# A change to a kernel

A Trainium2 kernel in raw Bass. Each change is traced through the code before it is run; then its result is given, and at the end why.

## The inputs

From the reference program:

~~~python
kernel_name = 'mk_gnn_preln_d2_gnn_r32_72d554'
~~~

The reference program's inputs, by name, type and shape:

~~~text
x: float32 [3125, 256]
src: int32 [53125]
dst: int32 [53125]
edge_attr_64: float32 [53125, 64]
L0_gnn_W1: float32 [64, 256]
L0_gnn_b1: float32 [256]
L0_gnn_W2: float32 [256, 256]
L0_gnn_b2: float32 [256]
L0_gnn_U1: float32 [512, 256]
L0_gnn_c1: float32 [256]
L0_gnn_U2: float32 [256, 256]
L0_gnn_c2: float32 [256]
L1_gnn_W_in: float32 [256, 256]
L1_gnn_b_in: float32 [256]
L1_gnn_W_out: float32 [256, 256]
L1_gnn_b_out: float32 [256]
~~~

## The kernel

This version passes the check below. Parts that the changes do not touch are left out, as marked.

~~~python
import concourse.bass as bass
from concourse import mybir
from contextlib import ExitStack
FP32 = mybir.dt.float32
FP16 = mybir.dt.float16
BF16 = mybir.dt.bfloat16
I32 = mybir.dt.int32
U32 = mybir.dt.uint32
ALU = mybir.AluOpType
ACT = mybir.ActivationFunctionType
AX = mybir.AxisListType
N_NODES = 3125
N_EDGES = 53125
D = 256
R = 64
P = 125
NT = N_NODES // P
EC = N_EDGES // P
NSTEPS = 6
# ... lines 20 to 27 left out
NW = TG * GW
CHK = 114
SLOT = 25
NCH = EC // SLOT
Q = 25
NPATCH = N_NODES // Q
PPB = P // Q
PW = 4
KEYS = NT * Q
MAGIC = 1.5 * 2.0 ** 23
# ... lines 38 to 43 stand in the diff
        self.eng, self.sem, self.n = eng, sem, 0
    def __call__(self, ins):
        self.n += 1
        ins.then_inc(self.sem, 1)
        self.eng.wait_ge(self.sem, self.n)
def prepare(nc, t, x, src, dst, h_dram):
    with ExitStack() as ctx:
        sb = lambda n, s, d: ctx.enter_context(nc.sbuf_tensor(n, s, d))
        sem = lambda n: ctx.enter_context(nc.semaphore(n))
# ... lines 53 to 59 left out
        after = sb("after", [CHK, (N_EDGES - 1) // CHK], I32)
# ... lines 61 to 63 left out
        bucket_h = sb("bucket_h", [P, EC], FP16)
        hot = sb("hot", [P, NT, EC], FP16)
        pick = sb("pick", [P, 2 * NT - 1], FP16)
# ... lines 67 to 71 left out
        made, chain, var_ready, std_ready, norm_ready, h_ready, h_out = (
            sem(n) for n in ("made", "prep_chain", "var_ready", "std_ready", "norm_ready", "h_ready", "h_out"))
        ids_in, next_in, hot_made, histogram, falls_ready, groups_ready, ends_set, passed_ready, rows_set = (
            sem(n) for n in ("ids_in", "next_in", "hot_made", "histogram", "falls_ready", "groups_ready", "ends_set",
                             "passed_ready", "rows_set"))
        XC = 5
        x_in = [sem(f"x_in{c}") for c in range(NT // XC)]
        block = ctx.enter_context(nc.Block())
        @block.sync
        def _(sp):
            sp.dma_start(t.dst_i[:, :], dst.rearrange("(p c) -> p c", p=P)).then_inc(ids_in, 16)
            sp.dma_start(here[:, :], dst[0:N_EDGES - 1].rearrange("(p c) -> p c", p=CHK)).then_inc(next_in, 16)
            sp.dma_start(after[:, :], dst[1:N_EDGES].rearrange("(p c) -> p c", p=CHK)).then_inc(next_in, 16)
            x_v = x.rearrange("(n p) d -> p n d", p=P)
            for c in range(NT // XC):
                sp.dma_start(xs[:, c * XC:(c + 1) * XC, :], x_v[:, c * XC:(c + 1) * XC, :]).then_inc(x_in[c], 16)
            h_v = h_dram.rearrange("(n p) d -> p n d", p=P)
            for c in range(NT // XC):
                sp.wait_ge(h_ready, c + 1)
                sp.dma_start(h_v[:, c * XC:(c + 1) * XC, :], hs[:, c * XC:(c + 1) * XC, :]).then_inc(h_out, 16)
            sp.wait_ge(h_out, 16 * (NT // XC))
# ... lines 93 to 111 left out
        def _(pe):
            pe.wait_ge(made, 10)
            for b in range(NT):
                pe.wait_ge(hot_made, b + 2)
                last = nc.tensor.matmul(ps_hot[0:NT, 0:EC], pick[:, NT - 1 - b:2 * NT - 1 - b], hot[:, b, :],
                                        start=(b == 0), stop=(b == NT - 1))
            last.then_inc(histogram, 1)
            pe.wait_ge(falls_ready, 1)
            nc.tensor.matmul(ps[:, 8:9], t.ones[0:CHK, :], falls[:, :], start=True, stop=True)
            pe.wait_ge(groups_ready, 1)
            nc.tensor.matmul(ps[:, 0:1], t.before[0:NT, :], groups, start=True, stop=True).then_inc(ends_set, 1)
            pe.wait_ge(passed_ready, 1)
            nc.tensor.matmul(ps_row[:, 0:2 * NG], t.ones[0:NT - 1, :], passed[0:NT - 1, :, :].rearrange("p a g -> p (a g)"),
                             start=True, stop=True).then_inc(rows_set, 1)
        @block.scalar
        def _(act):
            act.wait_ge(var_ready, 1)
            nc.scalar.activation(rstd[:, :], nmr[:, :], ACT.Sqrt).then_inc(std_ready, 1)
            act.wait_ge(norm_ready, 1)
            for n in range(NT):
                last = nc.scalar.activation(hs[:, n, :], xs[:, n, :], ACT.Relu, bias=nmr[:, n:n + 1],
                                            scale=rstd[:, n:n + 1])
                if n % XC == XC - 1:
                    last.then_inc(h_ready, 1)
        @block.vector
        def _(dve):
            link = Link(dve, chain)
# ... lines 139 to 145 left out
            link(v.tensor_scalar(bucket[:, :], t.dst_f[:, :], -float(P // 2), 1.0 / P, ALU.add, ALU.mult))
# ... lines 147 to 164 left out
            v.scalar_tensor_tensor(out=nmr[:, :], in0=mv[:, :, 0], scalar=-1.0, in1=rstd[:, :],
                                   op0=ALU.mult, op1=ALU.mult).then_inc(norm_ready, 1)
# ... lines 167 to 170 left out
            v.tensor_scalar(groups, groups, MAGIC, None, ALU.subtract).then_inc(groups_ready, 1)
# ... lines 172 to 175 left out
            v.tensor_scalar(passed[:, 1, :], t.cols[0:NT, 0:NG], end, spare, ALU.is_ge, ALU.mult).then_inc(passed_ready, 1)
# ... lines 177 to 186 left out
def edge_sort(nc, t, src, attr, in_order):
    with ExitStack() as ctx:
        sb = lambda n, s, d: ctx.enter_context(nc.sbuf_tensor(n, s, d))
        sem = lambda n: ctx.enter_context(nc.semaphore(n))
# ... lines 191 to 205 left out
        ids_in, chain, filled, passed, counted, totals = (
            sem("s_" + n) for n in ("ids_in", "chain", "filled", "passed", "counted", "totals"))
        attr_in = [sem("attr_in0"), sem("attr_in1")]
        scattered = [sem("scattered0"), sem("scattered1")]
# ... lines 210 to 212 left out
        block = ctx.enter_context(nc.Block())
        @block.sync
        def _(sp):
            def load(c, q, turn):
                if turn is not None:
                    sp.wait_ge(scattered[q], turn * SENT)
                sp.dma_start(attrs[:, q, :, :], attr_v[:, c, :, :]).then_inc(attr_in[q], 16)
            with sp.If(sp.value_load(t.unsorted[0:1, 0:1], min_val=0, max_val=N_EDGES) > 0):
                sp.dma_start(src_i[:, :], src.rearrange("(p c) -> p c", p=P)).then_inc(ids_in, 16)
                load(0, 0, None)
                load(1, 1, None)
                with sp.Fori(1, HALVES) as k:
                    load(2 * k, 0, k)
                    load(2 * k + 1, 1, k)
                load(NCH - 1, 0, HALVES)
        @block.gpsimd
        def _(pool):
            pool.memset(t.gate_cell[:, :], 0.0).then_inc(passed, 1)
            def scatter(q, turn):
# ... lines 232 to 234 left out
                for s in range(SLOT):
                    at = slot_pos[:, q, s:s + 1].bitcast(U32)
# ... lines 237 to 248 left out
        def _(pe):
            with pe.If(pe.value_load(t.unsorted[0:1, 0:1], min_val=0, max_val=N_EDGES) > 0):
                pe.wait_ge(counted, 1)
                nc.tensor.matmul(ps[:, 0:NPATCH], t.before[0:P, :], cnt[:, :], start=True, stop=True)
                nc.tensor.matmul(ps[:, 128:128 + NPATCH], t.ones[0:P, :], cnt[:, :], start=True, stop=True).then_inc(totals, 1)
        @block.vector
        def _(dve):
# ... lines 256 to 263 left out
            with dve.If(dve.value_load(t.unsorted[0:1, 0:1], min_val=0, max_val=N_EDGES) > 0):
# ... lines 265 to 277 left out
                dve.sem_inc(counted, 1)
# ... lines 279 to 284 left out
                with dve.Fori(0, NPATCH) as b:
# ... lines 286 to 289 left out
                    v.tensor_tensor(hot[:, :], hot[:, :], rank[:, :], ALU.mult).then_inc(chain, 1)
# ... lines 291 to 306 left out
def need(eng, sem, value):
    if not isinstance(value, int) or value > 0:
        eng.wait_ge(sem, value)
# ... lines 310 to 322 left out
def split_row(nc, link, t, parts, row, work):
    v = nc.vector
    hi, rest = work[:, 0, :], work[:, 1, :]
    acc = work[:, 2, :]
# ... lines 327 to 332 left out
    link(v.scalar_tensor_tensor(out=acc, in0=hi, scalar=t.ident[0:3, 1:2], in1=acc, op0=ALU.mult, op1=ALU.add))
    link(v.tensor_tensor(rest, rest, hi, ALU.subtract))
    link(v.scalar_tensor_tensor(out=acc, in0=rest, scalar=t.ident[0:3, 2:3], in1=acc, op0=ALU.mult, op1=ALU.add))
    link(v.tensor_copy(parts[:, :], acc))
def edge_messages(nc, t, x, h_dram, src, dst, attr, in_order, W1, b1, W2, b2):
    with ExitStack() as ctx:
        sb = lambda n, s, d: ctx.enter_context(nc.sbuf_tensor(n, s, d))
        pb = lambda n, s: ctx.enter_context(nc.psum_tensor(n, s, FP32))
        sem = lambda n: ctx.enter_context(nc.semaphore(n))
# ... lines 342 to 347 left out
        at = sb("attr_tile", [128, 2, NW, R], FP32)
# ... lines 349 to 366 left out
        (w_in, b_split, chain, turned, copied, up_done, sig_ready, hid_ready, gate_done,
         gate_ready, msg_ready, high_ready, low_ready, ids_ready, hot_ready, sum_done, sum_added, passed) = (sem("m_" + n) for n in names)
        rec_in = [sem("rec_in0"), sem("rec_in1")]
        ids_chain, w1_clear, xh_in = sem("ids_chain"), sem("w1_clear"), sem("xh_in")
        hg_in = [sem("hg_in0"), sem("hg_in1")]
        DEPTH = 4
        LOADS = 3 * TG * 16
        block = ctx.enter_context(nc.Block())
# ... lines 375 to 421 left out
        def _(pe):
            pe.wait_ge(w_in, 7 * 16)
            pe.wait_ge(b_split, 1)
            def step(back):
# ... lines 426 to 453 left out
                if g is not None:
                    pe.wait_ge(high_ready, g.n + 1)
                    pe.wait_ge(low_ready, g.n + 1)
# ... lines 457 to 466 left out
        def _(act):
            act.wait_ge(w_in, 7 * 16)
            def step(back):
                g = back(3)
                if g is not None:
                    act.wait_ge(msg_ready, g.n + 1)
                    need(act, sum_done, (g.n - 1) * TG)
                    nc.scalar.mul(msg_hi[:, g.slot, :, 0:D], msg[:, :, :], MSG_SCALE).then_inc(high_ready, 1)
# ... lines 475 to 497 left out
        def _(dve):
# ... lines 499 to 505 left out
            dve.sem_inc(b_split, 1)
            def step(back):
                g = back(0)
                if g is not None:
# ... lines 510 to 514 left out
                    v.tensor_tensor(local, ids[:, g.slot, 1, :, :], of_group(t.bucket_node), ALU.subtract).then_inc(ids_chain, 1)
# ... lines 516 to 519 left out
                    v.scalar_tensor_tensor(out=local, in0=skip[:, g.slot, :, :], scalar=-float(4 * N_NODES), in1=local,
                                           op0=ALU.mult, op1=ALU.add).then_inc(ids_ready, 1)
# ... lines 522 to 530 left out
                if g is not None:
                    dve.wait_ge(high_ready, g.n + 1)
                    v.scalar_tensor_tensor(out=msg_lo[:, g.slot, :, :], in0=msg[:, :, :], scalar=MSG_SCALE,
                                           in1=msg_hi[:, g.slot, :, 0:D], op0=ALU.mult, op1=ALU.subtract).then_inc(low_ready, 1)
                g = back(2)
                if g is not None:
# ... lines 537 to 540 left out
                    v.tensor_tensor(msg[:, :, :], gate[:, :, :], hg[:, g.slot, :, :], ALU.mult).then_inc(msg_ready, 1)
# ... lines 542 to 556 left out
def node_update(nc, t, x1_dram, src, dst, in_order, U1, c1, U2, c2):
    with ExitStack() as ctx:
        sb = lambda n, s, d: ctx.enter_context(nc.sbuf_tensor(n, s, d))
        pb = lambda n, s: ctx.enter_context(nc.psum_tensor(n, s, FP32))
        sem = lambda n: ctx.enter_context(nc.semaphore(n))
# ... lines 562 to 576 left out
        (w_in, b_split, chain, sums_set, turned, copied, up_done, sig_ready, hid_ready,
         down_done, base_ready, x1_ready, stats_ready) = (sem("u_" + n) for n in names)
        stored = sem("x1_stored")
        DEPTH = 2
        block = ctx.enter_context(nc.Block())
        @block.sync
        def _(sp):
            sp.dma_start(u1[:, :, :], U1.rearrange("(m p) n -> p m n", p=128)).then_inc(w_in, 16)
            sp.dma_start(u2[:, :, :], U2.rearrange("(m p) n -> p m n", p=128)).then_inc(w_in, 16)
            sp.dma_start(c1c[:, :], c1.rearrange("(m p) -> p m", p=128), allow_slow_non_contiguous=True).then_inc(w_in, 16)
            for r in range(3):
                sp.dma_start(c2r[r:r + 1, :], c2.rearrange("(o n) -> o n", o=1)).then_inc(w_in, 16)
            load_patches(sp, t, (0, SHARE[0]), src, dst, in_order, t.patches_in)
            sp.wait_ge(x1_ready, NT)
            sp.dma_start(x1_dram.rearrange("(n p) d -> p n d", p=P), t.x1[:, :, :]).then_inc(stored, 16)
            sp.wait_ge(stored, 16)
        @block.gpsimd
        def _(pool):
            def step(back):
                g = back(0)
                if g is not None:
                    need(pool, turned, g.n - 1)
                    pool.tensor_copy(cat[:, g.slot, 0, :], t.h[:, bass.ds(g.n, 1), :].rearrange("p o d -> p (o d)")).then_inc(sums_set, 1)
                    pool.tensor_copy(cat[:, g.slot, 1, :], t.sums[:, bass.ds(g.n, 1), 0:D].rearrange("p o d -> p (o d)")).then_inc(sums_set, 1)
            pipeline(pool, NT, DEPTH, step)
# ... lines 602 to 650 left out
        def _(dve):
# ... lines 652 to 655 left out
            dve.sem_inc(b_split, 1)
# ... lines 657 to 682 left out
def node_input(nc, t, y_dram, src, dst, in_order, Win, bin_):
    with ExitStack() as ctx:
        sb = lambda n, s, d: ctx.enter_context(nc.sbuf_tensor(n, s, d))
        pb = lambda n, s: ctx.enter_context(nc.psum_tensor(n, s, FP32))
        sem = lambda n: ctx.enter_context(nc.semaphore(n))
# ... lines 688 to 704 left out
        (w_in, b_split, chain, var_ready, std_ready, norm_ready, h_ready, turned_, copied, in_done,
         sig_ready, y_ready, chunk_done, max_ready, max_all, stored) = (sem("i_" + n) for n in names)
        DEPTH = 1
        block = ctx.enter_context(nc.Block())
        @block.sync
        def _(sp):
            sp.dma_start(wi[:, :, :], Win.rearrange("(m p) n -> p m n", p=128)).then_inc(w_in, 16)
            for r in range(3):
                sp.dma_start(bir[r:r + 1, :], bin_.rearrange("(o n) -> o n", o=1)).then_inc(w_in, 16)
            load_patches(sp, t, (SHARE[0], SHARE[1]), src, dst, in_order, t.patches_in)
        @block.gpsimd
        def _(pool):
            pool.memset(big[:, :], 0.0).then_inc(max_all, 1)
            load_patches(pool, t, (SHARE[1], SHARE[2]), src, dst, in_order, t.patches_in_too)
            pool.wait_ge(max_ready, 1)
            pool.partition_all_reduce(big[:, 1:2], big[:, 0:1], 128, bass.bass_isa.ReduceOp.max).then_inc(max_all, 1)
            pool.wait_ge(max_all, 2)
        @block.tensor
        def _(pe):
            def step(back):
                g = back(0)
                if g is not None:
                    pe.wait_ge(h_ready, g.n + 1)
                    need(pe, copied, g.n)
                    turn_chunk(nc, psT, h2[:, g.slot, :, :], t.ident).then_inc(turned_, 1)
                g = back(1)
                if g is not None:
                    if isinstance(g.n, int) and g.n == 0:
                        pe.wait_ge(w_in, 4 * 16)
                        pe.wait_ge(b_split, 1)
                    pe.wait_ge(copied, g.n + 1)
                    need(pe, y_ready, g.n)
                    multiply_chunk(nc, psY, hT[:, g.slot, :], wi, t.ones_h, bip).then_inc(in_done, 1)
            pipeline(pe, NCHUNK, DEPTH, step)
        @block.scalar
        def _(act):
# ... lines 741 to 743 left out
            def step(back):
                g = back(0)
                if g is not None:
                    need(act, turned_, g.n - 1)
                    for n in range(CH):
                        at = bass.ds(g.n * CH + n, 1)
                        last = nc.scalar.activation(h2[:, g.slot, n, :], t.x1[:, at, :].rearrange("p o d -> p (o d)"), ACT.Relu,
                                                    bias=nmr[:, at], scale=rstd[:, at])
# ... lines 752 to 760 left out
                if g is not None:
                    act.wait_ge(y_ready, g.n + 1)
                    act.dma_start(y_v[:, bass.ds(g.n * CH, CH), :], y[:, bass.ds(g.n * CH, CH), :]).then_inc(stored, 16)
            y_v = y_dram.rearrange("(n p) d -> p n d", p=P)
            pipeline(act, NCHUNK, DEPTH + 1, step)
            act.wait_ge(stored, 16 * NCHUNK)
        @block.vector
        def _(dve):
            link = Link(dve, chain)
# ... lines 770 to 776 left out
            v.scalar_tensor_tensor(out=nmr[:, :], in0=mv[:, :, 0], scalar=-1.0, in1=rstd[:, :],
                                   op0=ALU.mult, op1=ALU.mult).then_inc(norm_ready, 1)
            dve.wait_ge(w_in, 4 * 16)
            split_row(nc, link, t, bip, bir, biw)
            dve.sem_inc(b_split, 1)
            def step(back):
# ... lines 783 to 790 left out
                if g is not None:
                    dve.wait_ge(sig_ready, g.n + 1)
                    of_chunk = y[:, bass.ds(g.n * CH, CH), :]
                    for (of, gate), (_, to) in zip(products(psY, sg[:, :, :]), products(psY, of_chunk)):
                        last = v.tensor_tensor(to, of, gate, ALU.mult)
# ... lines 796 to 798 left out
            pipeline(dve, NCHUNK, DEPTH, step)
            dve.wait_ge(chunk_done, NCHUNK)
# ... lines 801 to 806 left out
            link(v.tensor_scalar(t.scale[:, 0:1].bitcast(I32), bits(2), -1.0, float((254 + 13) << 23), ALU.mult, ALU.add))
            link(v.tensor_scalar(t.scale[:, 1:2].bitcast(I32), bits(2), float(13 << 23), None, ALU.subtract))
def load_patches(eng, t, patches, src, dst, in_order, loaded):
    def load(src, dst):
        with eng.Fori(*patches) as n:
            row = eng.value_load(t.patch_row[0:1, bass.ds(n, 1)], min_val=0, max_val=N_EDGES - PW * WIN)
            for k, a in enumerate((src, dst)):
                eng.dma_start(t.patch_ids[:, k, bass.ds(n * PW, PW)],
                              a[bass.ds(row, PW * WIN)].rearrange("(p j) -> p j", j=PW)).then_inc(loaded, 16)
    with eng.If(eng.value_load(t.unsorted[0:1, 0:1], min_val=0, max_val=N_EDGES) > 0):
        load(in_order[0], in_order[1])
# ... lines 818 to 824 stand in the diff
        NE = NPATCH * PW
        source = sb("source", [128, NE], FP32)
        first_i = sb("first_i", [128, NPATCH, PW], I32)
# ... lines 828 to 834 stand in the diff
        KH = (NT + 1) // 2
        ps = [ctx.enter_context(nc.psum_tensor(f"ps_count{i}", [128, 2, 512], FP32)) for i in range(2)]
        chain, made, part_ready, key_ready, window_done, taken = (
# ... lines 838 to 849 stand in the diff
                g = back(0)
                if g is None:
                    return
                pe.wait_ge(part_ready, g.n + 1)
                need(pe, taken, g.n - 1)
                for j in range(PW):
                    pe.wait_ge(key_ready, g.n * PW + j + 1)
                    for h in range(2):
                        k0, k1 = tiles(h)
                        last = nc.tensor.matmul(ps[g.slot][:, h, 0:(k1 - k0) * Q], hot_part[:, g.slot, j, :],
                                                hot_key[:, g.slot, j, k0 * Q:k1 * Q], start=(j == 0), stop=(j == PW - 1))
                last.then_inc(window_done, 1)
            pipeline(pe, NPATCH, 0, step)
        @block.scalar
        def _(act):
            def take(b, c, slot):
                act.wait_ge(window_done, b * PPB + (c + 1))
                bucket = t.counts[0:P, bass.ds(b * N_NODES, N_NODES)].rearrange("p (k j) -> p k j", k=NT)
                for h in range(2):
                    k0, k1 = tiles(h)
                    last = nc.scalar.copy(bucket[:, k0:k1, c * Q:(c + 1) * Q],
                                          ps[slot][0:P, h, 0:(k1 - k0) * Q].rearrange("p (k j) -> p k j", j=Q))
                last.then_inc(taken, 1)
            with act.Fori(0, NT // 2) as pair:
                for n in range(2 * PPB):
                    take(pair * 2 + n // PPB, n % PPB, n % 2)
            for n in range((NT // 2) * 2 * PPB, NPATCH):
                take(n // PPB, n % PPB, n % 2)
        @block.vector
        def _(dve):
            link = Link(dve, chain)
# ... lines 881 to 884 left out
            link(v.tensor_copy(source[:, :], t.patch_ids[:, 0, :]))
            link(v.tensor_scalar(key[:, :], source[:, :], -float(P // 2), 1.0 / P, ALU.add, ALU.mult))
            link(v.tensor_scalar(key[:, :], key[:, :], MAGIC, None, ALU.add))
            link(v.tensor_scalar(key[:, :], key[:, :], MAGIC, None, ALU.subtract))
            link(v.scalar_tensor_tensor(out=part[:, :], in0=key[:, :], scalar=-float(P), in1=source[:, :],
                                        op0=ALU.mult, op1=ALU.add))
            dve.wait_ge(made, 3)
            link(v.tensor_tensor(local[:, :], t.patch_ids[:, 1, :], flat(first_i[:, :, :]), ALU.subtract))
            link(v.tensor_scalar(ok[:, :], local[:, :], 0.0, None, ALU.is_ge))
            link(v.scalar_tensor_tensor(out=ok[:, :], in0=local[:, :], scalar=float(Q), in1=ok[:, :],
                                        op0=ALU.is_lt, op1=ALU.mult))
            link(v.scalar_tensor_tensor(out=key[:, :], in0=key[:, :], scalar=float(Q), in1=local[:, :],
                                        op0=ALU.mult, op1=ALU.add))
            link(v.scalar_tensor_tensor(out=key[:, :], in0=key[:, :], scalar=1.0, in1=ok[:, :], op0=ALU.add, op1=ALU.mult))
            link(v.tensor_scalar(key[:, :], key[:, :], 1.0, None, ALU.subtract))
# ... lines 900 to 912 left out
def degrees(nc, t):
    with ExitStack() as ctx:
        sb = lambda n, s, d: ctx.enter_context(nc.sbuf_tensor(n, s, d))
        sem = lambda n: ctx.enter_context(nc.semaphore(n))
# ... lines 917 to 926 left out
        chain, place_made, split_ready, summed = (sem("d_" + n) for n in ("chain", "place_made", "split_ready", "summed"))
        block = ctx.enter_context(nc.Block())
        @block.gpsimd
        def _(pool):
            pool.iota(place_i[:, :], pattern=[[-Q, PPB]], base=0, channel_multiplier=1).then_inc(place_made, 1)
        @block.tensor
        def _(pe):
            pe.wait_ge(split_ready, 1)
            nc.tensor.matmul(ps[:, 0:NPATCH], t.ones[0:P, :], split[:, :, :].rearrange("p b q -> p (b q)"),
                             start=True, stop=True).then_inc(summed, 1)
        @block.vector
        def _(dve):
            link = Link(dve, chain)
            v = nc.vector
            link(v.tensor_scalar(deg[:, :], t.sums[:, :, D], 1.0 / MSG_SCALE, None, ALU.mult))
# ... lines 942 to 944 left out
            link(v.scalar_tensor_tensor(out=in_patch[:, :], in0=place[:, :], scalar=float(Q), in1=in_patch[:, :],
                                        op0=ALU.is_lt, op1=ALU.mult))
            v.tensor_tensor(split[:, :, :], deg[:, :].rearrange("p (b o) -> p b o", o=1).to_broadcast([P, NT, PPB]),
                            in_patch[:, :].rearrange("p (o q) -> p o q", o=1).to_broadcast([P, NT, PPB]), ALU.mult).then_inc(split_ready, 1)
            link(v.tensor_scalar(inv[:, :], deg[:, :], 1.0, None, ALU.max))
            for i in range(NSTEPS):
                link(v.tensor_scalar(t.inv_deg[:, 1, i, :], inv[:, :], float(i + 1), None, ALU.mult))
                link(v.reciprocal(t.inv_deg[:, 0, i, :], t.inv_deg[:, 1, i, :]))
                link(v.tensor_scalar(t.inv_deg[:, 1, i, :], t.inv_deg[:, 0, i, :], 1.0 / LOW, None, ALU.mult))
            dve.wait_ge(summed, 1)
            link(v.tensor_copy(edges[:, :], ps[:, 0:NPATCH]))
            link(v.tensor_tensor_scan(start[:, :], t.ones[:, 0:NPATCH], edges[:, :], 0.0, ALU.mult, ALU.add))
            link(v.tensor_tensor(start[:, :], start[:, :], edges[:, :], ALU.subtract))
# ... lines 958 to 978 stand in the diff
        one = lambda a: a.rearrange("p (o d) -> p o d", o=1)
        block = ctx.enter_context(nc.Block())
        def steps(eng, do):
            for c in range(2):
                for i in range(NSTEPS):
                    at = (c * NSTEPS + i) * NT
                    for n in range(SL):
                        do(c, i, Turn(0, n, SL), at)
                    with eng.Fori(1, NT // SL) as k:
                        for n in range(SL):
# ... lines 989 to 1005 stand in the diff
                            pe.wait_ge(val_ready, r * (2 * NT) + (m - SL + 1))
                        for k in range(NT):
                            if n == 0 and (k == 0 or k > NT - SL):
                                pe.wait_ge(term_ready, r * (2 * NT) + (m + max(k, NT - SL) + 1))
                            last = nc.tensor.matmul(ps[m % SL][:, 0:2 * HALF],
                                                    t.counts[0:P, n * N_NODES + k * P:n * N_NODES + k * P + 128],
                                                    term[odd][:, k, :], start=(k == 0), stop=(k == NT - 1))
                        last.then_inc(product, 1)
        @block.scalar
        def _(act):
            def do(c, i, g, at):
                n = g.n + at
                q = g.slot
                act.wait_ge(product, n + 1)
                need(act, val_ready, n - SL + 1)
                nc.scalar.activation(low[:, q, :], ps[q][0:P, HALF:2 * HALF], ACT.Copy,
                                     scale=t.inv_deg[:, 1, i, bass.ds(g.n, 1)]).then_inc(low_ready, 1)
                if i < NSTEPS - 1:
                    made = term[(i + 1) % 2]
                    act.wait_ge(val_ready, n + 1)
                    nc.scalar.copy(made[:, bass.ds(g.n, 1), 0:HALF], one(val[:, q, :])).then_inc(high_ready, 1)
                    act.wait_ge(rest_ready, n - c * NT + 1)
                    nc.scalar.mul(made[:, bass.ds(g.n, 1), HALF:2 * HALF], one(rest[:, q, :]), LOW).then_inc(term_ready, 1)
# ... lines 1029 to 1050 stand in the diff
                if not isinstance(n, int) or n >= SL:
                    dve.wait_ge(acc_ready, n - SL + 1)
                v.scalar_tensor_tensor(out=val[:, q, :], in0=ps[q][0:P, 0:HALF], scalar=t.inv_deg[:, 0, i, bass.ds(g.n, 1)],
                                       in1=low[:, q, :], op0=ALU.mult, op1=ALU.add).then_inc(val_ready, 1)
                if i < NSTEPS - 1:
                    dve.wait_ge(high_ready, n - c * NT + 1)
                    v.tensor_tensor(rest[:, q, :], val[:, q, :], term[(i + 1) % 2][:, bass.ds(g.n, 1), 0:HALF].rearrange("p o d -> p (o d)"),
                                    ALU.subtract).then_inc(rest_ready, 1)
                else:
# ... lines 1060 to 1065 stand in the diff
    with ExitStack() as ctx:
        sb = lambda n, s, d: ctx.enter_context(nc.sbuf_tensor(n, s, d))
        sem = lambda n: ctx.enter_context(nc.semaphore(n))
        acc = sb("acc_all", [P, NT, D], FP32)
        total = sb("total", [P, NT, D], FP32)
        rows = sb("rows", [128, 2, GW, D], FP32)
        idx = sb("row_idx", [128, 2, GW], I32)
        hot = sb("hot_row", [128, 2, GW, P], FP32)
        ps = [ctx.enter_context(nc.psum_tensor(f"ps_gather{i}", [128, 512], FP32)) for i in range(2)]
        names = ["chain", "acc_in", "ids_ready", "hot_ready", "product", "added", "term_ready", "stored", "passed", "scaled", "out_done"]
        chain, acc_in, ids_ready, hot_ready, product, added, term_ready, stored, passed, scaled, out_done = (sem("e_" + n) for n in names)
        rows_in = [sem("rows_in0"), sem("rows_in1")]
        tiled = lambda a: a.rearrange("(n p) d -> p n d", p=P)
        block = ctx.enter_context(nc.Block())
        crowded = lambda eng: eng.If(eng.value_load(t.crowded[0:1, 0:1], min_val=0, max_val=1) > 0)
        @block.sync
        def _(sp):
            with crowded(sp):
                sp.dma_start(acc[:, :, :], tiled(y_dram)).then_inc(acc_in, 16)
                for i in range(NSTEPS):
                    sp.wait_ge(term_ready, i + 1)
                    sp.dma_start(tiled(term_dram), total[:, :, :]).then_inc(stored, 16)
                sp.wait_ge(scaled, 1)
                sp.dma_start(tiled(d_dram), acc[:, :, :]).then_inc(out_done, 16)
                sp.wait_ge(stored, 16 * NSTEPS)
                sp.wait_ge(out_done, 16)
        @block.gpsimd
        def _(pool):
            with crowded(pool):
                pool.memset(t.gate_cell[:, :], 0.0).then_inc(passed, 1)
                for i in range(NSTEPS):
                    def step(back):
# ... lines 1098 to 1101 left out
                        need(pool, product, n - 1)
                        pool.wait_ge(ids_ready, n + 1)
                        if i > 0 and isinstance(g.n, int):
                            pool.wait_ge(stored, 16 * i)
                        pool.wait_ge(passed, n + 1)
                        pool.tensor_tensor(t.gate_cell[:, 1:2], t.gate_cell[:, 0:1], t.gate_cell[:, 0:1], ALU.add).then_inc(passed, 1)
                        for j in range(GW):
                            pool.indirect_dma_start(
                                out=rows[:, g.slot, j, :], out_offset=None, in_=(term_dram if i else y_dram)[:, :],
# ... lines 1111 to 1115 left out
        def _(pe):
            with crowded(pe):
                for i in range(NSTEPS):
                    def step(back):
# ... lines 1120 to 1125 left out
                        need(pe, added, n - 1 + (i + 1) if not isinstance(n, int) or n > 1 else 0)
# ... lines 1127 to 1129 left out
                        last.then_inc(product, 1)
                    pipeline(pe, NG, 0, step)
        @block.vector
        def _(dve):
            v = nc.vector
            with crowded(dve):
                for i in range(NSTEPS):
                    if i > 0:
                        dve.wait_ge(stored, 16 * i)
                    v.memset(total[:, :, :], 0.0).then_inc(added, 1)
                    def step(back):
                        g = back(0)
                        if g is not None:
# ... lines 1143 to 1145 left out
                            need(dve, product, n - 1)
# ... lines 1147 to 1150 left out
                        if g is not None:
                            n = g.n + i * NG
                            b = dve.value_load(t.group_bucket_i[0:1, bass.ds(g.n, 1)], min_val=0, max_val=NT - 1)
                            dve.wait_ge(product, n + 1)
# ... lines 1155 to 1159 left out
                    v.tensor_tensor(total[:, :, :], total[:, :, :],
                                    t.inv_deg[:, 0, i, :].rearrange("p (n o) -> p n o", o=1).to_broadcast([P, NT, D]),
                                    ALU.mult).then_inc(term_ready, 1)
                    dve.wait_ge(term_ready, i + 1)
                    if i == 0:
                        dve.wait_ge(acc_in, 16)
                    else:
                        dve.wait_ge(chain, i)
# ... lines 1168 to 1175 stand in the diff
                                   src[:, u // 2, (u % 2) * 128:(u % 2 + 1) * 128], ident[0:P, 0:P])
    return last
def turned(psT, out):
    full = 2 * CH // 4
    return [(psT[:, 0:full, 0:4 * P], out[:, 0:full * 4 * P].rearrange("p (b c) -> p b c", b=full)),
            (psT[:, full, 0:(2 * CH - 4 * full) * P], out[:, full * 4 * P:2 * CH * P])]
def multiply_chunk(nc, psO, xT, w, ones, bias_parts):
    for n in range(CH):
# ... lines 1184 to 1189 left out
def products(psO, tiles):
    even = CH // 2
    return [(psO[0:P, 0:even, :].rearrange("p b (h d) -> p (b h) d", h=2), tiles[:, 0:2 * even, :]),
            (psO[0:P, even:even + 1, 0:D], tiles[:, 2 * even:CH, :])]
def node_output(nc, t, x1_dram, d_dram, Wout, bout, out):
    with ExitStack() as ctx:
        sb = lambda n, s, d: ctx.enter_context(nc.sbuf_tensor(n, s, d))
        pb = lambda n, s: ctx.enter_context(nc.psum_tensor(n, s, FP32))
        sem = lambda n: ctx.enter_context(nc.semaphore(n))
# ... lines 1199 to 1202 left out
        acc = sb("acc_out", [P, NCHUNK, CH, D], FP32)
        x1 = sb("x1_out", [P, NCHUNK, CH, D], FP32)
        dT = sb("dT", [128, 2, 2 * CH * P], FP32)
# ... lines 1206 to 1208 left out
        w_in, b_split, chain, turned_, copied, out_done, res_ready = (sem("o_" + n) for n in names)
        acc_in = [sem(f"acc_in{c}") for c in range(NCHUNK)]
        x1_in = [sem(f"x1_in{c}") for c in range(NCHUNK)]
        stored = sem("out_stored")
        block = ctx.enter_context(nc.Block())
        rows = lambda a, c: a.rearrange("(c n p) d -> c p n d", n=CH, p=P)[c]
        @block.sync
        def _(sp):
            for c in range(NCHUNK):
                sp.dma_start(acc[:, c, :, :], rows(d_dram, c)).then_inc(acc_in[c], 16)
                if c == 0:
                    sp.dma_start(wo[:, :, :], Wout.rearrange("(m p) n -> p m n", p=128)).then_inc(w_in, 16)
                sp.dma_start(x1[:, c, :, :], rows(x1_dram, c)).then_inc(x1_in[c], 16)
            for c in range(NCHUNK):
                sp.wait_ge(res_ready, c + 1)
                sp.dma_start(rows(out, c), x1[:, c, :, :]).then_inc(stored, 16)
            sp.wait_ge(stored, 16 * NCHUNK)
        @block.tensor
        def _(pe):
            for c in range(NCHUNK + 1):
                if c < NCHUNK:
                    pe.wait_ge(acc_in[c], 16)
                    if c > 0:
                        pe.wait_ge(copied, c)
                    turn_chunk(nc, psT, acc[:, c, :, :], t.ident).then_inc(turned_, 1)
                if c > 0:
                    if c == 1:
                        pe.wait_ge(w_in, 4 * 16)
                        pe.wait_ge(b_split, 1)
                    pe.wait_ge(copied, c)
                    if c > 1:
                        pe.wait_ge(res_ready, c - 1)
                    multiply_chunk(nc, psO, dT[:, (c - 1) % 2, :], wo, t.ones_h, bop).then_inc(out_done, 1)
        @block.scalar
        def _(act):
            for r in range(3):
                act.dma_start(bor[r:r + 1, :], bout.rearrange("(o n) -> o n", o=1)).then_inc(w_in, 16)
            for c in range(NCHUNK):
                act.wait_ge(turned_, c + 1)
                if c > 1:
                    act.wait_ge(out_done, c - 1)
                for of, to in turned(psT, dT[:, c % 2, :]):
                    last = nc.scalar.activation(to, of, ACT.Copy, scale=t.scale[:, 1:2])
                last.then_inc(copied, 1)
        @block.vector
        def _(dve):
            link = Link(dve, chain)
            dve.wait_ge(w_in, 4 * 16)
            split_row(nc, link, t, bop, bor, bow)
            dve.sem_inc(b_split, 1)
            for c in range(NCHUNK):
                dve.wait_ge(out_done, c + 1)
                dve.wait_ge(x1_in[c], 16)
                for of, to in products(psO, x1[:, c, :, :]):
                    last = nc.vector.tensor_tensor(to, to, of, ALU.add)
                last.then_inc(res_ready, 1)
class Tables:
    pass
def gnn_kernel(nc, x, src, dst, attr, W1, b1, W2, b2, U1, c1, U2, c2, Win, bin_, Wout, bout, out):
    dram = lambda n, s: nc.dram_tensor(n, s, FP32).ap()
    h_dram = dram("h_nodes", [N_NODES, D])
    in_order = (nc.dram_tensor("src_in_order", [N_EDGES], I32).ap(), nc.dram_tensor("dst_in_order", [N_EDGES], I32).ap(),
# ... lines 1271 to 1276 stand in the diff
    with ExitStack() as ctx:
        keep = lambda scope: (lambda n, s, d: scope.enter_context(nc.sbuf_tensor(n, s, d)))
        sb = keep(ctx)
        t.ident = sb("ident", [128, 128], FP32)
        t.ones_h = sb("ones_h", [128, 128], BF16)
        t.gate_cell = sb("gate_cell", [1, 2], FP32)
# ... lines 1283 to 1285 left out
        t.scale = sb("scale", [128, 2], FP32)
        t.inv_deg = sb("inv_deg", [P, 2, NSTEPS, NT], FP32)
# ... lines 1288 to 1294 left out
        with ExitStack() as nodes:
            sb = keep(nodes)
            t.before = sb("before", [128, 128], FP32)
# ... lines 1298 to 1311 left out
            t.sums = nodes.enter_context(nc.sbuf_tensor("sums", [P, NT, D + 1], FP32))
            t.x1 = nodes.enter_context(nc.sbuf_tensor("x1", [P, NT, D], FP32))
            t.h = nodes.enter_context(nc.sbuf_tensor("h", [P, NT, D], FP32))
            edge_messages(nc, t, x, h_dram, src, dst, attr, in_order, W1, b1, W2, b2)
            t.moments = nodes.enter_context(nc.sbuf_tensor("moments", [P, NT, 6], FP32))
            degrees(nc, t)
            node_update(nc, t, x1_dram, src, dst, in_order, U1, c1, U2, c2)
# ... lines 1319 to 1326 stand in the diff
        "L0_gnn_U2", "L0_gnn_c2", "L1_gnn_W_in", "L1_gnn_b_in", "L1_gnn_W_out", "L1_gnn_b_out"]
def kernel(**inputs):
    import numpy as _np
    import concourse.bacc as _bacc
    from concourse import mybir as _mybir
    from concourse.bass_utils import run_bass_kernel_spmd as _run
    nc = _bacc.Bacc("TRN2", target_bir_lowering=False, num_devices=1)
    arrays, args = {}, []
    for name in _INS:
# ... lines 1336 to 1340 left out
        args.append(nc.dram_tensor(f"in_{name}", a.shape, _mybir.dt.from_np(a.dtype), kind="ExternalInput").ap())
    args.append(nc.dram_tensor("out_0", (N_NODES, D), FP32, kind="ExternalOutput").ap())
# ... lines 1343 to 1345 left out
~~~

## The check

Each version is built for the chip and then run in the instruction-level simulator with its race detector on. The run must end, and the outputs must be finite and agree with the reference within bounds. A version can fail by a data race, a semaphore race, a deadlock, NaN or inf, wrong values, a read of memory that it has not written, or a refusal by the build. The simulator fills memory that was never written with NaN and refuses most reads of bytes that still belong to an earlier tile.

## Change 1, to the kernel above

~~~diff
--- before.py
+++ after.py
@@ -38,6 +38,8 @@
 HALF = D // 2
 MSG_SCALE = 1024.0
 COLS = 256
+CH = 5
+NCHUNK = NT // CH
 LOW = 2048.0
 class Link:
     def __init__(self, eng, sem):
@@ -818,7 +820,7 @@
     with eng.Else():
         load(src, dst)
 SHARE = (52, 87, NPATCH)
-def count_edges(nc, t):
+def count_edges(nc, t, y_dram, scaled_dram, pair_dram):
     with ExitStack() as ctx:
         sb = lambda n, s, d: ctx.enter_context(nc.sbuf_tensor(n, s, d))
         sem = lambda n: ctx.enter_context(nc.semaphore(n))
@@ -828,7 +830,10 @@
         local = sb("local", [128, NE], FP32)
         key = sb("key", [128, NE], FP32)
         part = sb("part", [128, NE], FP32)
-        ok = sb("ok", [128, NE], FP32)
+        ok = source
+        ys = sb("ys", [P, CH, HALF], FP32)
+        ys_rest = sb("ys_rest", [P, CH, HALF], FP32)
+        ys_pair = sb("ys_pair", [P, CH, 2 * HALF], FP16)
         cols_h = sb("cols_h", [128, KEYS], FP16)
         hot_part = sb("hot_part", [128, 2, PW, 128], FP16)
         hot_key = sb("hot_key", [128, 2, PW, KEYS], FP16)
@@ -838,12 +843,44 @@
             sem("c_" + n) for n in ("chain", "made", "part_ready", "key_ready", "window_done", "taken"))
         block = ctx.enter_context(nc.Block())
         tiles = lambda h: (0, KH) if h == 0 else (KH, NT)
+        ys_in, ys_scaled, ys_high, ys_left, ys_low, ys_out, pair_out = (
+            sem("c_" + n) for n in ("ys_in", "ys_scaled", "ys_high", "ys_left", "ys_low", "ys_out", "pair_out"))
+        by_half = lambda a: a.rearrange("(n p) (c d) -> c p n d", p=P, c=2)
+        parts = [(c, slice(k * CH, (k + 1) * CH)) for c in range(2) for k in range(NCHUNK)]
+        @block.sync
+        def _(sp):
+            for i, (c, n) in enumerate(parts):
+                if i > 0:
+                    sp.wait_ge(ys_left, i)
+                    sp.wait_ge(ys_out, 16 * i)
+                sp.dma_start(ys[:, :, :], by_half(y_dram)[c][:, n, :]).then_inc(ys_in, 16)
+                sp.wait_ge(ys_scaled, i + 1)
+                sp.dma_start(by_half(scaled_dram)[c][:, n, :], ys[:, :, :]).then_inc(ys_out, 16)
+                if c == 1:
+                    sp.wait_ge(ys_low, i + 1)
+                    sp.dma_start(pair_dram.rearrange("(n p) d -> p n d", p=P)[:, n, :], ys_pair[:, :, :]).then_inc(pair_out, 16)
+            sp.wait_ge(ys_out, 16 * len(parts))
+            sp.wait_ge(pair_out, 16 * NCHUNK)
         @block.gpsimd
         def _(pool):
             pool.iota(first_i[:, :, :], pattern=[[Q, NPATCH], [0, PW]], base=0, channel_multiplier=0).then_inc(made, 1)
             pool.iota(cols_h[:, :], pattern=[[1, KEYS]], base=0, channel_multiplier=0,
                       allow_small_or_imprecise_dtypes=True).then_inc(made, 1)
             pool.memset(t.counts[:, NT * N_NODES:NT * N_NODES + 8], 0.0).then_inc(made, 1)
+            for i, (c, n) in enumerate(parts):
+                pair = t.term[0][:, n, :] if c == 0 else ys_pair[:, :, :]
+                pool.wait_ge(ys_in, 16 * (i + 1))
+                pool.tensor_scalar(ys[:, :, :], ys[:, :, :], t.scale[0:P, 0:1], None, ALU.mult).then_inc(ys_scaled, 1)
+                pool.wait_ge(ys_scaled, i + 1)
+                if i > NCHUNK:
+                    pool.wait_ge(pair_out, 16 * (i - NCHUNK))
+                pool.tensor_copy(pair[:, :, 0:HALF], ys[:, :, :]).then_inc(ys_high, 1)
+                pool.wait_ge(ys_high, i + 1)
+                if i > 0:
+                    pool.wait_ge(ys_low, i)
+                pool.tensor_tensor(ys_rest[:, :, :], ys[:, :, :], pair[:, :, 0:HALF], ALU.subtract).then_inc(ys_left, 1)
+                pool.wait_ge(ys_left, i + 1)
+                pool.tensor_scalar(pair[:, :, HALF:2 * HALF], ys_rest[:, :, :], LOW, None, ALU.mult).then_inc(ys_low, 1)
         @block.tensor
         def _(pe):
             def step(back):
@@ -958,21 +995,21 @@
             link(v.tensor_scalar(t.patch_row[:, :], start[:, :], float(N_EDGES - PW * WIN), None, ALU.min))
             link(v.tensor_reduce(most[:, :], edges[:, :], AX.X, ALU.max))
             link(v.tensor_scalar(t.crowded[:, :], most[:, :], float(PW * WIN), None, ALU.is_gt))
-def diffusion(nc, t, y_dram, d_dram):
+def diffusion(nc, t, scaled_dram, pair_dram, d_dram):
     with ExitStack() as ctx:
         sb = lambda n, s, d: ctx.enter_context(nc.sbuf_tensor(n, s, d))
         sem = lambda n: ctx.enter_context(nc.semaphore(n))
-        term = [sb(f"term{i}", [P, NT, 2 * HALF], FP16) for i in range(2)]
+        term = t.term
         acc = sb("acc", [P, NT, HALF], FP32)
         SL = 5
         low = sb("low_sum", [P, SL, HALF], FP32)
         rest = low
         val = sb("val", [P, SL, HALF], FP32)
         ps = [ctx.enter_context(nc.psum_tensor(f"ps_term{i}", [128, 512], FP32)) for i in range(SL)]
-        names = ["chain", "y_in", "product", "low_ready", "val_ready", "high_ready", "rest_ready", "term_ready", "acc_ready", "stored"]
-        chain, y_in, product, low_ready, val_ready, high_ready, rest_ready, term_ready, acc_ready, stored = (
+        names = ["turn_open", "pair_in", "y_in", "product", "low_ready", "val_ready", "high_ready", "rest_ready", "term_ready", "acc_ready", "stored"]
+        turn_open, pair_in, y_in, product, low_ready, val_ready, high_ready, rest_ready, term_ready, acc_ready, stored = (
             sem("f_" + n) for n in names)
-        y_v = y_dram.rearrange("(n p) (c d) -> c p n d", p=P, c=2)
+        y_v = scaled_dram.rearrange("(n p) (c d) -> c p n d", p=P, c=2)
         d_v = d_dram.rearrange("(n p) (c d) -> c p n d", p=P, c=2)
         PER = NT * NSTEPS
         PAIRS = NSTEPS // 2
@@ -989,17 +1026,23 @@
                             do(c, i, Turn(k, n, SL), at)
         @block.sync
         def _(sp):
+            sp.dma_start(acc[:, :, :], y_v[0]).then_inc(y_in, 16)
+            sp.wait_ge(product, PER - NT)
+            sp.dma_start(term[0][:, :, :], pair_dram.rearrange("(n p) d -> p n d", p=P)).then_inc(pair_in, 16)
             for c in range(2):
-                if c:
-                    sp.wait_ge(stored, 16)
-                sp.dma_start(acc[:, :, :], y_v[c]).then_inc(y_in, 16)
-                sp.wait_ge(acc_ready, (c + 1) * PER)
-                sp.dma_start(d_v[c], acc[:, :, :]).then_inc(stored, 16)
-            sp.wait_ge(stored, 32)
+                for k in range(NCHUNK):
+                    n = slice(k * CH, (k + 1) * CH)
+                    sp.wait_ge(acc_ready, (c + 1) * PER - NT + (k + 1) * CH)
+                    sp.dma_start(d_v[c][:, n, :], acc[:, n, :]).then_inc(stored, 16)
+                    sp.wait_ge(stored, 16 * (c * NCHUNK + k + 1))
+                    if c == 0:
+                        sp.dma_start(acc[:, n, :], y_v[1][:, n, :]).then_inc(y_in, 16)
         @block.tensor
         def _(pe):
             with pe.Fori(0, 2 * PAIRS) as r:
                 for odd in range(2):
+                    if odd == 0:
+                        pe.wait_ge(turn_open, r + 1)
                     for n in range(NT):
                         m = odd * NT + n
                         if m >= SL:
@@ -1029,22 +1072,15 @@
             steps(act, do)
         @block.vector
         def _(dve):
-            link = Link(dve, chain)
             v = nc.vector
-            def split_y(c):
-                dve.wait_ge(y_in, 16 * (c + 1))
-                if c:
-                    dve.wait_ge(product, PER)
-                    dve.wait_ge(term_ready, PER)
-                link(v.tensor_scalar(acc[:, :, :], acc[:, :, :], t.scale[0:P, 0:1], None, ALU.mult))
-                link(v.tensor_copy(term[0][:, :, 0:HALF], acc[:, :, :]))
-                link(v.tensor_tensor(term[1][:, :, :].bitcast(FP32), acc[:, :, :], term[0][:, :, 0:HALF], ALU.subtract))
-                v.tensor_scalar(term[0][:, :, HALF:2 * HALF], term[1][:, :, :].bitcast(FP32), LOW, None,
-                                ALU.mult).then_inc(term_ready, NT)
-                dve.wait_ge(term_ready, c * PER + NT)
+            dve.sem_inc(term_ready, NT)
             def do(c, i, g, at):
+                if i % 2 == 0 and isinstance(g.n, int) and g.n == 0:
+                    if at > 0:
+                        dve.wait_ge(val_ready, at)
+                    dve.sem_inc(turn_open, 1)
                 if i == 0 and isinstance(g.n, int) and g.n == 0:
-                    split_y(c)
+                    dve.wait_ge(y_in, 16 * (1 + c * NCHUNK))
                 n = g.n + at
                 q = g.slot
                 dve.wait_ge(low_ready, n + 1)
@@ -1060,6 +1096,10 @@
                     dve.wait_ge(val_ready, n + 1)
                 a = acc[:, bass.ds(g.n, 1), :]
                 v.tensor_tensor(a, a, one(val[:, q, :]), ALU.add).then_inc(acc_ready, 1)
+                if c == 0 and i == NSTEPS - 1 and isinstance(g.n, int) and g.n == SL - 1:
+                    dve.wait_ge(pair_in, 16)
+                    dve.wait_ge(term_ready, PER)
+                    dve.sem_inc(term_ready, NT)
             steps(dve, do)
             dve.wait_ge(acc_ready, 2 * PER)
 def gathered_diffusion(nc, t, y_dram, term_dram, d_dram):
@@ -1168,8 +1208,6 @@
                     v.tensor_tensor(acc[:, :, :], acc[:, :, :], total[:, :, :], ALU.add).then_inc(chain, 1)
                     dve.wait_ge(chain, i + 1)
                 v.tensor_scalar(acc[:, :, :], acc[:, :, :], t.scale[0:P, 0:1], None, ALU.mult).then_inc(scaled, 1)
-CH = 5
-NCHUNK = NT // CH
 def turn_chunk(nc, psT, src, ident):
     for u in range(2 * CH):
         last = nc.tensor.transpose(psT[:, u // 4, (u % 4) * P:(u % 4 + 1) * P],
@@ -1271,6 +1309,8 @@
                 dram("attr_in_order", [N_EDGES, R]))
     x1_dram = dram("x1_nodes", [N_NODES, D])
     y_dram = dram("y_nodes", [N_NODES, D])
+    scaled_dram = dram("y_scaled", [N_NODES, D])
+    pair_dram = nc.dram_tensor("y_pairs", [N_NODES, D], FP16).ap()
     d_dram = dram("diffused", [N_NODES, D])
     term_dram = dram("gathered_term", [N_NODES, D])
     t = Tables()
@@ -1319,8 +1359,10 @@
             node_input(nc, t, y_dram, src, dst, in_order, Win, bin_)
         with ExitStack() as graph:
             t.counts = graph.enter_context(nc.sbuf_tensor("counts", [128, NT * N_NODES + 8], FP16))
-            count_edges(nc, t)
-            diffusion(nc, t, y_dram, d_dram)
+            t.term = [graph.enter_context(nc.sbuf_tensor("term0", [P, NT, 2 * HALF], FP16))]
+            count_edges(nc, t, y_dram, scaled_dram, pair_dram)
+            t.term.append(graph.enter_context(nc.sbuf_tensor("term1", [P, NT, 2 * HALF], FP16)))
+            diffusion(nc, t, scaled_dram, pair_dram, d_dram)
         gathered_diffusion(nc, t, y_dram, term_dram, d_dram)
         node_output(nc, t, x1_dram, d_dram, Wout, bout, out)
 _INS = ["x", "src", "dst", "edge_attr_64", "L0_gnn_W1", "L0_gnn_b1", "L0_gnn_W2", "L0_gnn_b2", "L0_gnn_U1", "L0_gnn_c1",
~~~

### Trace

**1. The hunks in order.**
- `CH = 5` and `NCHUNK = NT // CH` move to the top. NT = 25, so NCHUNK = 5.
- `count_edges` gains three DRAM arguments.
- `ok` becomes an alias of `source`. `ys`, `ys_rest` and `ys_pair` are new.
- Seven semaphores, a sync stream, and ten rounds of Pool work are added there.
- `diffusion` takes `scaled_dram` and `pair_dram`. `term` becomes `t.term`, `chain` goes, and `turn_open` and `pair_in` arrive.
- Its sync stream loads `term[0]` for the second half and stores and reloads `acc` in five pieces.
- PE waits on `turn_open`. `split_y` is removed, and DVE increments `turn_open` and `term_ready` itself.
- `term0` is allocated before `count_edges`, and `term1` after it.

**2. The alias `ok = source`.** `part` is the last printed reader of `source`, inside `link(...)`, so DVE waits for that read to finish. `ok` is first written by `link(v.tensor_scalar(ok[:, :], local[:, :], 0.0, ...))`, two links later. Each later use of `ok` is linked. Lines 900 to 912 are left out, and nothing printed reads `source` again.

**3. Space in `count_edges`.** NE = 500 and KEYS = 625. Bytes per partition:
- `source`, `first_i`, `local`, `key`, `part`: 10000
- `ys`, `ys_rest`, `ys_pair`: 3 × 2560 = 7680
- `cols_h` 1250, `hot_part` 2048, `hot_key` 10000
- `counts` 156266, `term0` 12800

The sum is 200044. Diffusion before the change held 156266 + 25600 + 12800 + 2560 + 2560 = 199786, and holds the same now. The new peak is therefore 258 bytes above one that fitted, before padding. The persistent tensors are partly left out (1283–1285, 1288–1294). The printed ones are `ident` 512, `ones_h` 256, `gate_cell` 8, `scale` 8 and `inv_deg` 1200, giving 202028 against roughly 212992. `patch_ids` is probably 4000 more. The full total cannot be formed, so a small risk remains.

**4. `ys` rounds: first, middle, last.**
- i = 0: SP loads, and `ys_in` reaches 16. Pool scales in place (`ys_scaled` 1), waits for that, copies to `term[0]`'s high half (`ys_high` 1), subtracts (`ys_left` 1), and multiplies into the low half (`ys_low` 1). SP stores `ys` after `ys_scaled` 1.
- i = 1: SP waits `ys_left` 1 and `ys_out` 16 before reloading. The copy finished before the subtraction began, so every Pool reader and the store are done.
- i = 9: `ys_in` 160 is needed, and only one load is ever outstanding.

Could `ys_rest` be overwritten early? `pool.wait_ge(ys_low, i)` stands before the subtraction. The Trainium skill's GPSIMD page says consecutive Pool instructions are not a barrier between cores. Here every dependent pair has a completion wait.

**5. `ys_pair` reuse.** At i = 5 it is first written. At i = 6 Pool waits `pair_out` ≥ 16, and at i = 9 it waits 64. SP stores piece 5 after `ys_low` 6 and before its round-6 load, so Pool's wait at i = 6 is fed without a cycle. Each later store follows Pool's wait on the earlier one. SP's final waits are `ys_out` 160 and `pair_out` 80, and `ys_low` 10 has been seen by then. All of `pair_dram` and `scaled_dram` is written before the block ends.

**6. Operands.** Pool touches only SBUF: fp32 in, fp16 out by conversion, and a `[P, 1]` scalar `t.scale[0:P, 0:1]`, which `node_input` writes. The DMAs move fp32 to fp32 and fp16 to fp16, so SP casts nothing. Shapes are [125, 5, 128] and [125, 5, 256] on both sides. `y_dram` is read after `act.wait_ge(stored, 16 * NCHUNK)` in `node_input`. `gathered_diffusion` still receives the unscaled `y_dram`.

**7. `term_ready` counts.** PE at r = 0, odd = 0 waits 21, then 22 to 25. `dve.sem_inc(term_ready, NT)` gives 25 at once, which is sound because `term[0]` was filled in the previous block. Act adds 25 for each of i = 0 to 4, reaching 150. PE at r = 2, odd = 1 waits 146 to 150. At r = 3 it waits 171 to 175. DVE supplies that jump at c = 0, i = 5, g.n = 4, after `pair_in` 16 and `term_ready` 150. Act's next increment follows product 151, which comes after PE's waits, so no other increment can meet them.

**8. Reloading `term[0]` in mid-run.** SP waits `product` ≥ 125. Steps 0 to 4 are then finished, and step 5 reads `term[1]`. Act last writes `term[0]` at i = 3, and DVE reads it then for `rest`. Both precede `term_ready`, which PE awaited for step 4. At i = 4 Act writes `term[1]`, and at i = 5 nothing. The DMA therefore has no live reader or writer. DVE asks for `pair_in` when product 130 already exists, so no deadlock follows.

**9. PSUM reuse across halves.** With `split_y` gone, PE could start r = 3 while slots 0 to 4 still hold step 5's tiles 20 to 24. Its `val_ready` wait is skipped for m < SL. What holds it? `pe.wait_ge(turn_open, r + 1)`. DVE increments only after `dve.wait_ge(val_ready, at)`: at = 50, 100, 150, 200, 250. `val_ready` 150 covers DVE's reads, and each of those followed `low_ready`, so Act's reads are covered too. The increments come at i = 0, 2, 4 in both halves, six in all, matching r + 1 = 1 to 6. The sequencer-only increment needs no engine completion beyond that explicit wait.

**10. Does `turn_open` close a cycle?** At c = 1, i = 0, the increment comes before DVE's `y_in` wait and before its `low_ready` wait. All earlier turns need only earlier products. PE's odd steps keep their `val_ready` waits. No cycle.

**11. `acc` pieces.** SP's first wait is `acc_ready` 150 − 25 + 5 = 130, the middle one 140, and the last of c = 0 is 150. It stores, waits `stored`, and reloads that slice while DVE works on other tiles. DVE at c = 1 waits `y_in` 16 × 6 = 96, the sum of all six loads, so no partial completion can satisfy it. At c = 0 the wait is 16, and only the first load can exist then. For c = 1 SP waits 280 to 300, ending at `stored` 160. In `acc`, tile n's next update waits `acc_ready` n − 4, past its own earlier update at n − 25.

**12. Act's slots at the switch.** Act at n = 150 waits `product` 151 and `val_ready` 146 before writing `low[0]`. It writes `term[1]` then, whose last PE reader was step 5, finished by that product. `high_ready` needs 126 after 125 from the first half, which is consistent. `link` is no longer used in diffusion's printed code.

**13. Weighing.** No fault was found. The riskiest new access is PE's early write to `ps[0]` in the second half, closed by `dve.wait_ge(val_ready, at)` before `dve.sem_inc(turn_open, 1)`. The remaining doubt is SBUF space, 258 bytes over a peak that fitted, plus the unseen lines. The forecast is a pass.

Verdict before the run: it passes the check (chance of passing: 85 in 100).

### Result

The version passed the check.

## Why change 1 passed

A near version failed with a data race:

~~~text
PsumBankConflict: PSUM bank conflict (core 0): PE WRITE(ps_term0) and the earlier DVE READ(ps_term0) both use PSUM bank 0, partitions 0-31, and nothing orders them: the earlier instruction is DVE instruction #3143 and engine PE is only synchronized with DVE instructions through #3141.
[cut]
~~~

From that version to this one:

~~~diff
--- before.py
+++ after.py
@@ -1007,6 +1007,6 @@
         val = sb("val", [P, SL, HALF], FP32)
         ps = [ctx.enter_context(nc.psum_tensor(f"ps_term{i}", [128, 512], FP32)) for i in range(SL)]
-        names = ["pair_in", "y_in", "product", "low_ready", "val_ready", "high_ready", "rest_ready", "term_ready", "acc_ready", "stored"]
-        pair_in, y_in, product, low_ready, val_ready, high_ready, rest_ready, term_ready, acc_ready, stored = (
+        names = ["turn_open", "pair_in", "y_in", "product", "low_ready", "val_ready", "high_ready", "rest_ready", "term_ready", "acc_ready", "stored"]
+        turn_open, pair_in, y_in, product, low_ready, val_ready, high_ready, rest_ready, term_ready, acc_ready, stored = (
             sem("f_" + n) for n in names)
         y_v = scaled_dram.rearrange("(n p) (c d) -> c p n d", p=P, c=2)
@@ -1042,4 +1042,6 @@
             with pe.Fori(0, 2 * PAIRS) as r:
                 for odd in range(2):
+                    if odd == 0:
+                        pe.wait_ge(turn_open, r + 1)
                     for n in range(NT):
                         m = odd * NT + n
@@ -1074,4 +1076,8 @@
             dve.sem_inc(term_ready, NT)
             def do(c, i, g, at):
+                if i % 2 == 0 and isinstance(g.n, int) and g.n == 0:
+                    if at > 0:
+                        dve.wait_ge(val_ready, at)
+                    dve.sem_inc(turn_open, 1)
                 if i == 0 and isinstance(g.n, int) and g.n == 0:
                     dve.wait_ge(y_in, 16 * (1 + c * NCHUNK))
~~~

The place most likely to break is the start of the second half, r = 3. PE waits on `val_ready` only `if m >= SL`, so its first five writes, to `ps[0]` through `ps[4]`, lean on other waits. Inside a half, the `term_ready` wait covers them, since Act adds to it after `rest_ready`, which follows `val_ready`. At r = 3, however, the counts 171 to 175 come from DVE's early `dve.sem_inc(term_ready, NT)`, issued after g.n = 4 of the last step. Tiles 145 to 149 are then still unread.

`dve.wait_ge(val_ready, at)` with at = 150, then `dve.sem_inc(turn_open, 1)`, and PE's `pe.wait_ge(turn_open, r + 1)` close this.

The near version lacks those lines. PE's last `val_ready` wait in r = 2 is 100 + 49 − 5 + 1 = 145, so tile 144 is covered and tile 145, in slot 0, is not. The message names a PE write and a DVE read of `ps_term0`, with PE synchronized through #3141 and the read at #3143. The pair is likely tile 145's read and tile 150's write.

The deciding rule is in the message. The PSUM page agrees: two engines on one bank and quadrant must be ordered. In the original, `split_y` raised `term_ready` only after those reads, which protected them.

On a chip. No chip run of this version is shown, and a pass in the simulator leaves that open.

The trace in hindsight. Step 9 decided it: it asked what holds PE at r = 3 with slots 0 to 4 still holding tiles 20 to 24, and closed it with `turn_open` after `val_ready` 150. The near run shows that this risk is real. Step 3's sums, 200044 and 199786, recount correctly; its "probably 4000" for `patch_ids` is a guess, and its total rested on left-out lines. Step 2 also rested on lines 900 to 912. The pass settles the space doubt for the build and the alias doubt for the simulator.

To carry over. When a change moves a semaphore increment earlier to prefetch data, check whether the wait it feeds also guarded the reuse of PSUM slots at that boundary, especially where the loop skips its own slot wait for the first trips.
